# A change to a kernel

A Trainium2 kernel in raw Bass. Each change is traced through the code before it is run; then its result is given, and at the end why.

## The inputs

From the reference program:

~~~python
kernel_name = 'mk_conv_seq_d2_conv_nchw128_r2_e094ff'
~~~

The reference program's inputs, by name, type and shape:

~~~text
x: float32 [32, 64, 56, 56]
L0_conv_w1: float32 [64, 64, 3, 3]
L0_conv_gamma1: float32 [64]
L0_conv_beta1: float32 [64]
L0_conv_w2: float32 [64, 64, 3, 3]
L0_conv_gamma2: float32 [64]
L0_conv_beta2: float32 [64]
L1_conv_a: float32 [64]
L1_conv_b: float32 [64]
L1_conv_alpha_table: float32 [32, 8]
L1_conv_mix: float32 [64, 8]
L1_conv_id_gain: float32 [64]
L1_conv_bias: float32 [64]
~~~

## The kernel

This version passes the check below. Parts that the changes do not touch are left out, as marked.

~~~python
from contextlib import ExitStack
import concourse.bass as bass
from concourse import mybir
F32 = mybir.dt.float32
F16 = mybir.dt.float16
BF16 = mybir.dt.bfloat16
I32 = mybir.dt.int32
U16 = mybir.dt.uint16
ALU = mybir.AluOpType
ACT = mybir.ActivationFunctionType
AX = mybir.AxisListType
N, C, H, W = 32, 64, 56, 56
P = 2 * C
PAIRS = N // 2
PX = H * W
TAPS = 9
CENTRE = 4
TAP_PARTS = ((CENTRE, 0), *((tap, part) for tap in range(TAPS) if tap != CENTRE for part in range(2)), (CENTRE, 1))
ROWS = 7
TILE = ROWS * W
TILES = 4
BANDS = 2
BAND = H // BANDS
EARLY_TILES = 2
EARLY_ROWS = ((0, 15), (27, 43))
LATE_ROWS = ((15, 27), (43, H))
BAND_PIECES = ((0, 8), (8, 15), (15, BAND))
HB = BAND + 2
COUNTS = 2 * TILES
BANK = 512
EPS = 1e-5
SPLIT = 64.0
K = 32
R = 8
CHUNK = PX // 2
CHUNKS = 2 * PAIRS
SUB = CHUNK // 4
QUADS = 4
TABLES = 5
STEPS = 16
CENTRES = STEPS + 1
ANCHORS = CENTRES // 2 + 1
KNOTS = K + 2
T_NEAR, T_FAR, T_SQ, T_LIN, T_VAL = range(TABLES)
EDGE_QUADS = (0, 1)
MIDDLE_QUADS = (2, 3)
QUAD_ORDER = MIDDLE_QUADS + EDGE_QUADS
QUADS_OF = (QUAD_ORDER, QUAD_ORDER, EDGE_QUADS, EDGE_QUADS, EDGE_QUADS)
GROUP = 32
LIN = 6
AHEAD = 4
SHIFT = 192.0
POINT = 2.0 ** 25
TOP = 33 * POINT - 128
WIDEN = 256.0
# ... lines 56 to 59 left out
def wait_past(eng, sem, count):
    if not isinstance(count, int) or count > 0:
        eng.wait_ge(sem, count)
def in_front(eng, value):
    number = value if not hasattr(value, "offset") else value.offset * 4
    if not isinstance(number, int):
        eng.to_reg(number)
    return value
def step_at(q, g):
    return 2 * (4 * (q % 2) + g) + (q in MIDDLE_QUADS)
def convolutions(nc, sem, keep, wts, par_dram, mix_t, alpha_t, x, y1, y2):
    with ExitStack() as ctx:
        def sb(name, shape, dt=F32):
            return ctx.enter_context(nc.sbuf_tensor(name, shape, dt))
# ... lines 74 to 86 left out
        tmp = sb("tmp", [P, 8])
        raw = [sb(f"w_raw{n}", [P, TAPS * C]) for n in range(2)]
        below = [sb(f"w_below{n}", [P, TAPS * C]) for n in range(2)]
        signs = [sb(f"w_signs{n}", [P, TAPS * C]) for n in range(2)]
        row_scale = sb("row_scale", [P, 2])
        mix_sb = sb("mix_sb", [R, P])
        mix_by_group = sb("mix_by_group", [R, 2, P])
        alpha_sb = sb("alpha_sb", [R, K])
        ident4 = sb("ident4", [P, GROUP])
        ctl = sb("ctl", [P, 3, K + 4])
        amax = sb("amax", [P, 3])
        inv = sb("inv", [P, 3])
        bend = sb("bend", [P, 3, KNOTS + 1])
        coef = sb("coef", [P, 3, TABLES, CENTRES])
        step = sb("step", [P, 3, TABLES, STEPS])
        halves = sb("halves", [P, TABLES])
        dsel = sb("dsel", [P, 2, TABLES, QUADS])
        dhi16 = sb("dhi16", [P, 2, TABLES, QUADS], F16)
        dhi = sb("dhi", [P, 2, TABLES, QUADS])
        dlo = sb("dlo", [P, 2, TABLES, QUADS])
        acc = ctx.enter_context(nc.psum_tensor("acc", [P, 2 * TILES, BANK], F32))
        ps_mean = acc[:, 0, TILE:TILE + 2]
        ps_small = acc[:, 2 * TILES - 1, TILE:BANK]
        par, cst, thr = keep["par"], keep["cst"], keep["thr"]
# ... lines 111 to 113 left out
        small_loaded = sem("small_loaded")
# ... lines 115 to 118 left out
        early_hi = sem("early_hi_done")
        early_lo = sem("early_lo_done")
        halo_hi = sem("halo_hi_done")
        halo_lo = sem("halo_lo_done")
        w_chain = sem("w_chain")
        w_ready = sem("first_weights_ready")
        second_weights_ready = sem("second_weights_ready")
        pool_chain = sem("pool_chain")
        averaging_ready = sem("averaging_ready")
        table_ready = sem("table_ready")
        table_copied = sem("table_copied")
        tile_begun = sem("tile_begun")
        steps_ready = sem("steps_ready")
        chain = sem("table_chain")
        normed = sem("normed")
        band_hi = sem("first_band_hi_done")
        band_lo = sem("first_band_lo_done")
        halo_chain = sem("halo_chain")
        bn_plain_ready = sem("bn_plain_ready")
# ... lines 138 to 150 left out
        def inner(t, first, end):
            return rows(t, first, end)
        def rows(t, first, end):
            return t[:, :].rearrange("p (h w) -> p h w", h=H)[:, first:end, :]
        def pieces(g, conv):
            if isinstance(g, int) and g == 0:
                return [(True, first, end) for first, end in EARLY_ROWS] + [(False, first, end) for first, end in LATE_ROWS]
            return [(False, 0, H)]
        def split_up(g, conv):
            return isinstance(g, int) and g == conv * PAIRS
        def late(g):
            return g + 2
        def lo_late(g, conv):
            return g + 2 if conv == 0 else PAIRS + 1 + 2 * (g - PAIRS + 1)
        def bands(t):
            return t[:, :].rearrange("p (r h w) -> p r h w", r=2, h=HB)
        def band_inner(t):
            return bands(t)[:, :, 1:1 + BAND, :]
        def halo_row(t, band):
            own = slice(band * C, (band + 1) * C)
            row = HB - 1 if band == 0 else 0
            return bands(t)[own, :, row, :]
        def halo_of(t, band):
            return t[band * C:(band + 1) * C, :].rearrange("p (r w) -> p r w", r=2)
        def rounds(eng, conv, body):
            first, last = conv * half_rounds, (conv + 1) * half_rounds - 1
            body(first, first)
            with eng.Fori(first + 1, last) as i:
                body(i, None)
            body(last, last)
        def is_last(n):
            return n in (half_rounds - 1, 2 * half_rounds - 1)
        @block.sync
        def _(sp):
            for first, end in EARLY_ROWS:
                sp.dma_start(xin[0][:, first * W:end * W], x[0][:, first * W:end * W]).then_inc(early_loaded, 16)
            for first, end in LATE_ROWS:
                sp.dma_start(xin[0][:, first * W:end * W], x[0][:, first * W:end * W]).then_inc(late_loaded, 16)
            sp.dma_start(xin[1][:, :], x[1]).then_inc(loaded[1], 16)
            for half in range(2):
                sp.dma_start(raw[1][half * C:(half + 1) * C, :], wts[1]).then_inc(w_loaded[1], 16)
                sp.dma_start(par[half * C:(half + 1) * C, :], par_dram).then_inc(small_loaded, 16)
                sp.dma_start(mix_sb[:, half * C:(half + 1) * C], mix_t).then_inc(small_loaded, 16)
                for g in range(4):
                    sp.dma_start(mix_by_group[:, half, g * GROUP:(g + 1) * GROUP],
                                 mix_t[:, half * GROUP:(half + 1) * GROUP]).then_inc(small_loaded, 16)
            sp.dma_start(alpha_sb[:, :], alpha_t).then_inc(small_loaded, 16)
            def halo_rows(t):
                images = t.rearrange("(h c) (r x) -> h c r x", h=BANDS, r=2)
                return images[1][:, :, 0:W], images[0][:, :, CHUNK - W:CHUNK]
            def load(g, b, conv):
                if conv == 0:
                    parts = [(xin[b][:, :], x[g])]
                else:
                    below, above = halo_rows(y1[g - PAIRS])
                    parts = [(xin[b][:, :], y1[g - PAIRS]), (halo_of(halo[b], 0), below), (halo_of(halo[b], 1), above)]
                return [(to, in_front(sp, frm)) for to, frm in parts]
            def body(i, n, dst, conv):
# ... lines 209 to 216 left out
                def load_after(g, b):
                    following = load(g + 2, b, conv)
                    used = in_front(sp, lo_late(g, conv))
                    sp.wait_ge(lo_done, used)
                    for to, frm in following:
                        sp.dma_start(to, frm).then_inc(loaded[b], 16)
                def store(g, b):
                    place = in_front(sp, dst[g - base])
                    done = in_front(sp, 2 * g + 2)
                    sp.wait_ge(evacuated, done)
                    sp.dma_start(place, yout[b][:, :]).then_inc(stored[b], 16)
# ... lines 228 to 234 left out
                for b in range(2):
                    if n == half_rounds - 1:
                        sp.wait_ge(lo_done, lo_late(2 * i + b, 0))
                        sp.wait_ge(stored[b], 16)
                        for to, frm in load(PAIRS + b, b, 1):
                            sp.dma_start(to, frm).then_inc(loaded[b], 16)
                    if b == 0 and is_last(n):
                        store(2 * i + 1, 1)
# ... lines 243 to 247 left out
        def _(pool):
            done = [0]
            def link(ins):
                done[0] += 1
                ins.then_inc(pool_chain, 1)
                pool.wait_ge(pool_chain, done[0])
            link(pool.memset(avg[:, :], 0.0))
            for base in (0, -C, C):
                link(pool.affine_select(out=avg[:, :], in_=avg[:, :], compare_op=ALU.not_equal, fill=0.5,
                                        base=base, pattern=[[-1, P]], channel_multiplier=1))
            pool.memset(tmp[:, 7:8], 0.0).then_inc(averaging_ready, 1)
            link(pool.memset(keep["ident"][:, :], 0.0))
            link(pool.affine_select(out=keep["ident"][:, :], in_=keep["ident"][:, :], compare_op=ALU.not_equal, fill=1.0,
                                    base=0, pattern=[[-1, P]], channel_multiplier=1))
            link(pool.memset(ident4[:, :], 0.0))
            for g in range(4):
                link(pool.affine_select(out=ident4[:, :], in_=ident4[:, :], compare_op=ALU.not_equal, fill=1.0,
                                        base=-g * GROUP, pattern=[[-1, GROUP]], channel_multiplier=1))
            link(pool.memset(cst[:, CELL_B:CELL_B + 1], SHIFT - 0.5 + 2.0 ** -10))
            link(pool.memset(cst[:, MINUS_1:MINUS_1 + 1], -1.0))
            for q in range(QUADS):
                for g in range(4):
                    above = SHIFT + 2 * (step_at(q, g) + 1)
                    link(pool.memset(thr[g * GROUP:(g + 1) * GROUP, q:q + 1],
                                     0.5 - above if q in EDGE_QUADS else above))
                    link(pool.memset(keep["above"][g * GROUP:(g + 1) * GROUP, q:q + 1], above))
            pool.wait_ge(w_loaded[1], 32)
            link(pool.tensor_scalar(below[1][:, :], raw[1][:, :], 0.0, None, ALU.is_lt))
            link(pool.tensor_scalar(signs[1][:, :], raw[1][:, :], 0.0, None, ALU.is_gt))
            link(pool.tensor_tensor(signs[1][:, :], signs[1][:, :], below[1][:, :], ALU.subtract))
            pool.wait_ge(w_chain, 2)
            for part in range(2):
                pool.tensor_scalar(w[1][part][:, :], signs[1][:, :], row_scale[:, part:part + 1],
                                   None, ALU.mult).then_inc(second_weights_ready, 1)
            pool.wait_ge(steps_ready, 1)
            for t in range(TABLES):
                for half in range(2):
                    for q in range(QUADS):
                        for part, d in enumerate((dhi, dlo)):
                            link(pool.tensor_scalar(keep["diag"][part][:, half, t, q, :], ident4[:, :],
                                                    d[:, half, t, q:q + 1], None, ALU.mult))
            keep["diag_ready"] = (pool_chain, done[0])
        def x_bands(b, first, end):
            return xin[b][:, :].rearrange("p (r h w) -> p r h w", r=2, h=BAND)[:, :, first:end]
        def split_bands(b, part, first, end):
            return band_inner(band_split[b][part])[:, :, first:end]
        @block.scalar
        def _(act):
# ... lines 296 to 310 left out
            def normalise(b, i):
                act.wait_ge(loaded[b], 16 * (half_rounds - 1 + b) + 48 * (i - half_rounds + 1))
                act.activation(xin[b][:, :], xin[b][:, :], ACT.Relu, bias=cst[:, BN1_B:BN1_B + 1],
                               scale=cst[:, BN1_S:BN1_S + 1]).then_inc(normed, 1)
# ... lines 315 to 339 left out
            def evacuate(g, b, i, conv, normalise_next):
                wait_past(act, stored[b], 16 * i)
                wait_past(act, counted, COUNTS * (g - 1))
                for part in range(2):
                    if isinstance(g, int) and g % PAIRS == PAIRS - 1:
                        act.wait_ge(counted, COUNTS * g + 4 * part + 4)
                    act.wait_ge(tile_done, TILES * g + 2 * part + 2)
                    act.activation(yout[b][:, :].rearrange("p (r k x) -> p k r x", r=2, k=TILES)[:, 2 * part:2 * part + 2],
                                   acc[:, 4 * part:4 * part + 4, 0:TILE].rearrange("p (k r) x -> p k r x", r=2),
                                   ACT.Copy).then_inc(evacuated, 1)
                    if part == 0 and normalise_next:
                        normalise(b, i + 1)
            def convolve(conv):
                start = conv * half_rounds
                hi_parts(2 * start, 0, start, conv)
                def body(i, n):
                    hi_parts(2 * i + 1, 1, i, conv)
                    evacuate(2 * i, 0, i, conv, conv == 1 and not is_last(n))
                    if not is_last(n):
                        hi_parts(2 * i + 2, 0, i + 1, conv)
                    evacuate(2 * i + 1, 1, i, conv, conv == 1 and not is_last(n))
                rounds(act, conv, body)
                act.wait_ge(var_ready, conv + 1)
                act.activation(tmp[:, 2:3], tmp[:, 1:2], ACT.Sqrt).then_inc(root_ready, 1)
                act.wait_ge(bn_ready, conv + 1)
            for half in range(2):
                act.dma_start(raw[0][half * C:(half + 1) * C, :], wts[0]).then_inc(w_loaded[0], 16)
            act.wait_ge(w_chain, 1)
            act.activation(tmp[:, 5:6], row_scale[:, 0:1], ACT.Sqrt)
# ... lines 369 to 371 left out
        def _(dve):
            count = {w_chain: 0, chain: 0, tail: 0}
            def link(ins, of):
                count[of] += 1
                ins.then_inc(of, 1)
                dve.wait_ge(of, count[of])
# ... lines 378 to 383 left out
            for part in range(2):
                dve.tensor_scalar(w[0][part][:, :], signs[0][:, :], row_scale[:, part:part + 1],
                                  None, ALU.mult).then_inc(w_ready, 1)
            def lo_parts(g, b, conv):
                if conv == 1:
# ... lines 389 to 397 left out
                    dve.wait_ge(halo_chain, 2 * so_far + 1)
                    dve.tensor_scalar(halo[b][:, :], halo[b][:, :], 0.0, None, ALU.max).then_inc(halo_chain, 1)
                    dve.wait_ge(halo_chain, 2 * so_far + 2)
                    if not (isinstance(g, int) and g < PAIRS + 2):
# ... lines 402 to 428 left out
                for early, first, end in pieces(g, conv):
# ... lines 430 to 435 left out
                    dve.scalar_tensor_tensor(out=inner(split[b][1], first, end), in0=inner(split[b][0], first, end),
                                             scalar=-SPLIT, in1=rows(xin[b], first, end), op0=ALU.mult,
                                             op1=ALU.add).then_inc(early_lo if early else lo_done, 1)
            def take_last_stats(g, base):
                for t in range(COUNTS):
                    k, r = divmod(t, 2)
                    dve.wait_ge(tile_done, TILES * g + k + 1)
                    dve.bn_stats(stats[:, COUNTS * (g - base) + t, :], acc[:, 2 * k + r, 0:TILE]).then_inc(counted, 1)
            def scaled_parameters():
                link(dve.tensor_scalar(par_hi[:, :], par[:, GAMMA1:BETA1 + 1], 1.0 / SPLIT, None, ALU.mult), chain)
            def most_of_stats(conv):
                dve.wait_ge(counted, (conv * PAIRS + PAIRS - 1) * COUNTS)
                link(dve.bn_aggr(most[:, :], stats[:, 0:(PAIRS - 1) * COUNTS, :]), tail)
                link(dve.tensor_scalar(most_scaled[:, :], most[:, :], 1 - 1 / PAIRS, None, ALU.mult), tail)
                link(dve.tensor_scalar(most_scaled[:, 1:2], most_scaled[:, 1:2], EPS, None, ALU.add), tail)
            def take_stats(g, b, base):
                for t in range(COUNTS):
                    part, r, k = t // 4, t // 2 % 2, t // 4 * 2 + t % 2
                    dve.wait_ge(evacuated, 2 * g + 1 + part)
                    own = slice((r * TILES + k) * TILE, (r * TILES + k + 1) * TILE)
                    dve.bn_stats(stats[:, bass.ds(COUNTS * (g - base) + t, 1), :], yout[b][:, own]).then_inc(counted, 1)
            def copy_table():
                dve.wait_ge(table_ready, 1)
                dve.tensor_copy(ctl[:, :, 2:K + 2],
                                ps_small[:, 0:3 * K].rearrange("p (l k) -> p l k", l=3)).then_inc(table_copied, 1)
            def normalised_tables():
                def col(c):
                    return cst[:, c:c + 1]
# ... lines 464 to 475 left out
                def knots(t, first, count, by):
                    return t[:, :, first:first + by * (count - 1) + 1:by]
# ... lines 478 to 498 left out
            def steps():
                for l in range(3):
                    link(dve.tensor_tensor(step[:, l, :, :], coef[:, l, :, 1:CENTRES], coef[:, l, :, 0:STEPS],
                                           ALU.subtract), chain)
                    signed = step[:, l, :, 0:STEPS:2]
                    link(dve.tensor_scalar(signed, signed, 0.5, None, ALU.mult), chain)
                signed = step[:, 0, :, 0:STEPS:2]
                link(dve.tensor_reduce(halves[:, :], signed, AX.X, ALU.add), chain)
                link(dve.tensor_copy(keep["plain"][:, :], coef[:, 0, :, 0]), chain)
                link(dve.tensor_tensor(keep["first"][:, :], keep["plain"][:, :], halves[:, :], ALU.add), chain)
                for half in range(2):
                    for g in range(4):
                        own = slice(g * GROUP, (g + 1) * GROUP)
                        for odd, quads in enumerate((EDGE_QUADS, MIDDLE_QUADS)):
                            link(dve.tensor_copy(dsel[own, half, :, quads[0]:quads[1] + 1],
                                                 step[own, 1 + half, :, 2 * g + odd:STEPS:8]), chain)
                link(dve.tensor_copy(dhi16[:, :, :, :], dsel[:, :, :, :]), chain)
                link(dve.tensor_copy(dhi[:, :, :, :], dhi16[:, :, :, :]), chain)
                dve.tensor_tensor(dlo[:, :, :, :], dsel[:, :, :, :], dhi[:, :, :, :],
                                  ALU.subtract).then_inc(steps_ready, 1)
            def position_constants():
                def col(c):
                    return cst[:, c:c + 1]
                half_k = (K - 1) / 2
                link(dve.tensor_scalar(col(U_S), par[:, SP_A:SP_A + 1], half_k * POINT, None, ALU.mult), chain)
# ... lines 524 to 532 left out
            def position_bias():
                def col(c):
                    return cst[:, c:c + 1]
                dve.wait_ge(bn_ready, 2)
                link(dve.scalar_tensor_tensor(out=col(U_B), in0=col(U_S), scalar=col(BN2_B), in1=col(U_FLOOR),
                                              op0=ALU.mult, op1=ALU.add), tail)
# ... lines 539 to 593 left out
                        coefficients()
                    if n == half_rounds:
                        position_constants()
                rounds(dve, conv, body)
                norm(conv, s, gamma)
            position_bias()
        @block.tensor
        def _(pe):
            def spline_tables():
                pe.wait_ge(small_loaded, 13 * 16)
                pe.wait_ge(evacuated, 2)
                for l, mix in enumerate((mix_sb[:, :], mix_by_group[:, 0, :], mix_by_group[:, 1, :])):
                    mm = pe.matmul(ps_small[:, l * K:(l + 1) * K], mix, alpha_sb[:, :], start=True, stop=True)
                mm.then_inc(table_ready, 1)
            def taps(b, weights, conv, k, parts):
                for tap, part in TAP_PARTS:
                    if part not in parts:
                        continue
                    dy, dx = tap // 3 - 1, tap % 3 - 1
# ... lines 613 to 629 left out
                def begin(k):
                    wait_past(pe, evacuated, 2 * (g - 1) + 1 + (k >= 2))
                    pe.sem_inc(tile_begun, 1)
# ... lines 633 to 680 left out
            for conv in range(2):
                def body(i, n):
                    for b in range(2):
                        conv_pair(2 * i + b, b, w[conv], conv)
# ... lines 685 to 689 left out
                pe.wait_ge(evacuated, 2 * (conv + 1) * PAIRS - 1)
                pe.matmul(ps_mean, avg[:, :], mv[:, :], start=True, stop=True).then_inc(mean_ready, 1)
def spline(nc, sem, keep, y2, x, out):
    with ExitStack() as ctx:
        def sb(name, shape, dt=F32):
            return ctx.enter_context(nc.sbuf_tensor(name, shape, dt))
# ... lines 696 to 698 left out
            edge_mask[s] = [sb(f"edge_mask{s}{q}", [P, 4, CHUNK], BF16) for q in range(len(EDGE_QUADS))]
            if s == 1:
                cell = [sb(f"cell{b}", [P, CHUNK], BF16) for b in range(2)]
        cell4 = [sb(f"cell4{b}", [P, 4, CHUNK], BF16) for b in range(2)]
        middle_mask = [sb(f"middle_mask{q}", [P, 4, CHUNK], BF16) for q in range(len(MIDDLE_QUADS))]
        offset = [sb(f"offset{b}", [P, CHUNK], I32) for b in range(2)]
        poly = [sb(f"poly{b}", [P, CHUNK]) for b in range(2)]
        far = [sb(f"far{b}", [P, CHUNK]) for b in range(2)]
        far_sq = sb("far_sq", [P, CHUNK])
        dist_sq = sb("dist_sq", [P, CHUNK])
        tab = [ctx.enter_context(nc.psum_tensor(f"tab{s}", [P, 4, BANK], F32)) for s in range(2)]
        cst, par, thr, first = keep["cst"], keep["par"], keep["thr"], keep["first"]
        y_loaded, x_loaded = keep["y_loaded"], keep["x_loaded"]
        copied = [sem(f"cell_copied{b}") for b in range(2)]
        stored = [sem(f"out_stored{b}") for b in range(LIN)]
        x_added = sem("x_added")
        far_added = sem("far_part_added")
        scaled = sem("scaled")
        sum_ready = sem("sum_ready")
# ... lines 718 to 744 left out
        def cc(c):
            return cst[:, c:c + 1]
        def quarters(t):
            return t[:, :].rearrange("p (q x) -> p q x", q=4)
        def summed(c, t):
            return tab[(c + t) % 2][:, :, 0:SUB]
        def mask_of(c, q):
            return edge_mask[c % 2][EDGE_QUADS.index(q)] if q in EDGE_QUADS else middle_mask[MIDDLE_QUADS.index(q)]
        def dve_masks(c):
            return len(QUAD_ORDER) + c * len(MIDDLE_QUADS) if c >= 0 else 0
        def edge_masks(c):
            return max(c, 0) * len(EDGE_QUADS)
        def used(c, t):
            return TABLES * c + t + 1
        def image_half(t, c):
            return t[c // 2][:, (c % 2) * CHUNK:(c % 2 + 1) * CHUNK]
        def lin_of(c):
            return lin[c % LIN]
        def copies(c):
            return 256 * (c // 2 + c % 2)
        def half(t, h):
            return t[:, h * 2 * SUB:(h + 1) * 2 * SUB]
        def spread_half(h, s):
            return (cell4[0][:, 2 * s:2 * s + 2, h * 2 * SUB:(h + 1) * 2 * SUB].rearrange("p j (u x) -> p j u x", u=2),
                    tab[s][:, :, 0:SUB].rearrange("p (j u) x -> p j u x", u=2))
        def conv_buffers_free(eng):
            for b in range(2):
                eng.wait_ge(keep["y_stored"][b], 16 * PAIRS)
        @block.sync
        def _(sp):
            def load(c):
                if c < LIN:
                    sp.wait_ge(sum_ready, AHEAD)
                wait_past(sp, stored[c % LIN], 16 * (c // LIN))
                sp.dma_start(lin_of(c)[:, :], image_half(y2, c)).then_inc(y_loaded[c % LIN], 16)
            def spread(c):
                sp.wait_ge(cell_ready, c + 1)
                wait_past(sp, mask_ready, dve_masks(c - 2))
                wait_past(sp, sign_mask_ready, edge_masks(c - 2))
                for g in range(4):
                    for j in range(4):
                        sp.dma_start(cell4[c % 2][g * GROUP:(g + 1) * GROUP, j, :],
                                     cell[c % 2][j * GROUP:(j + 1) * GROUP, :]).then_inc(copied[c % 2], 16)
            def store(c):
                sp.wait_ge(whole, c + 1)
                sp.dma_start(image_half(out, c), lin_of(c)[:, :]).then_inc(stored[c % LIN], 16)
            conv_buffers_free(sp)
            spread(1)
            for c in range(CHUNKS):
                if c + 4 < CHUNKS:
                    load(c + 4)
                if c + 2 < CHUNKS:
                    spread(c + 2)
                if c > 0:
                    store(c - 1)
            dst, c = image_half(out, CHUNKS - 1), CHUNKS - 1
            for half in range(2):
                own = slice(half * 2 * SUB, (half + 1) * 2 * SUB)
                sp.wait_ge(whole, CHUNKS + 2 * half + 1)
                sp.dma_start(dst[:, own], lin_of(c)[:, own]).then_inc(stored[c % LIN], 16)
            for b in range(LIN):
                sp.wait_ge(stored[b], 16 * (len(range(b, CHUNKS, LIN)) + (b == c % LIN)))
        @block.gpsimd
        def _(pool):
            def add_x(c):
                pool.wait_ge(scaled, c - AHEAD + 1)
                pool.dma_start(lin_of(c)[:, :], image_half(x, c), accum_op=ALU.add).then_inc(x_added, 16)
            def add_far(c):
                pool.wait_ge(far_part_ready, c + 1)
                pool.dma_start(lin_of(c)[:, :], far[c % 2][:, :], accum_op=ALU.add).then_inc(far_added, 16)
            for c in range(CHUNKS):
                if AHEAD <= c + 3 < CHUNKS:
                    add_x(c + 3)
                add_far(c)
        @block.scalar
        def _(act):
            def scale(c):
                act.wait_ge(y_loaded[c % LIN], 16 * (c // LIN + 1))
                act.activation(lin_of(c)[:, :], lin_of(c)[:, :], ACT.Identity, scale=cc(BN2_S)).then_inc(scaled, 1)
            def position(c):
                if c < AHEAD:
                    act.wait_ge(sum_ready, c + 1)
                else:
                    act.wait_ge(x_added, 16 * (c - AHEAD + 1))
                if c >= 2:
                    act.wait_ge(offset_ready, c - 1)
                    act.wait_ge(cell_ready, c - 1)
                act.activation(place[c % 2][:, :], lin_of(c)[:, :], ACT.Identity, bias=cc(U_B),
                               scale=cc(U_S)).then_inc(place_ready, 1)
            def cells(c):
                act.wait_ge(fixed_ready, c + 1)
                if c == 2:
                    act.wait_ge(spread_ready, 4)
                elif c > 2:
                    act.wait_ge(copied[c % 2], copies(c - 2))
                upper = place[c % 2][:, :].bitcast(U16)[:, 1:2 * CHUNK:2]
                act.activation(cell[c % 2][:, :], upper, ACT.Identity, bias=cc(CELL_B),
                               scale=2.0 ** -9).then_inc(cell_ready, 1)
            def position_half(h):
                act.wait_ge(sum_ready if h else sum_half, 1)
                act.activation(half(place[0], h), half(lin_of(0), h), ACT.Identity, bias=cc(U_B),
                               scale=cc(U_S)).then_inc(place_ready if h else place_half, 1)
            def cells_half(h):
                act.wait_ge(fixed_ready if h else fixed_half, 1)
                upper = place[0][:, :].bitcast(U16)[:, h * 4 * SUB + 1:(h + 1) * 4 * SUB:2]
                act.activation(half(cell[0], h), upper, ACT.Identity, bias=cc(CELL_B),
                               scale=2.0 ** -9).then_inc(cell_ready if h else cell_half, 1)
            def take_spread(h, s):
                act.wait_ge(spread_ready, 2 * h + s + 1)
                to, frm = spread_half(h, s)
                act.activation(to, frm, ACT.Copy).then_inc(taken_by_act, 1)
            def distance(c):
                act.wait_ge(offset_ready, c + 1)
                wait_past(act, whole, c - 1)
                act.activation(poly[c % 2][:, :], offset[c % 2][:, :], ACT.Abs, scale=1 / POINT).then_inc(dist_ready, 1)
            def far_distance(c):
                act.wait_ge(dist_ready, c + 1)
                wait_past(act, far_added, 16 * (c - 1))
                act.activation(far[c % 2][:, :], poly[c % 2][:, :], ACT.Relu, bias=cc(MINUS_1)).then_inc(far_ready, 1)
            def far_square(c):
                act.wait_ge(far_ready, c + 1)
                wait_past(act, slope_ready, c)
                act.activation(far_sq[:, :], far[c % 2][:, :], ACT.Square).then_inc(far_sq_ready, 1)
            def distance_square(c):
                act.wait_ge(offset_ready, c + 1)
                if c > 0:
                    act.wait_ge(table_used, used(c - 1, T_SQ))
                act.activation(dist_sq[:, :], offset[c % 2][:, :], ACT.Square, scale=1 / POINT).then_inc(dist_sq_ready, 1)
            def edge(c, q):
                act.wait_ge(copied[c % 2], copies(c))
                wait_past(act, table_ready, TABLES * (c - 1))
                act.activation(mask_of(c, q)[:, :, :], cell4[c % 2][:, :, :], ACT.Sign,
                               bias=thr[:, q:q + 1]).then_inc(sign_mask_ready, 1)
            for h in range(2):
                position_half(h)
# ... lines 880 to 911 left out
        def _(dve):
            def total(c):
                dve.wait_ge(y_loaded[c], 16)
                dve.wait_ge(x_loaded[c], 16)
                y_in, x_in = keep["opening"](c)
                dve.scalar_tensor_tensor(out=lin[c][:, :], in0=y_in[:, :], scalar=cc(BN2_S), in1=x_in[:, :],
                                         op0=ALU.mult, op1=ALU.add).then_inc(sum_ready, 1)
            def total_half(h):
                dve.wait_ge(y_loaded[0], 16)
                dve.wait_ge(x_loaded[0], 16)
                y_in, x_in = keep["opening"](0)
                dve.scalar_tensor_tensor(out=half(lin[0], h), in0=half(y_in, h), scalar=cc(BN2_S), in1=half(x_in, h),
                                         op0=ALU.mult, op1=ALU.add).then_inc(sum_ready if h else sum_half, 1)
            def fixed_half_chunk(h):
                dve.wait_ge(place_ready if h else place_half, 1)
                dve.tensor_scalar(half(place[0], h).bitcast(I32), half(place[0], h), cc(U_LO), cc(U_HI), ALU.max,
                                  ALU.min).then_inc(fixed_ready if h else fixed_half, 1)
            def take_spread(h, s):
                dve.wait_ge(spread_ready, 2 * h + s + 1)
                to, frm = spread_half(h, s)
                dve.tensor_copy(to, frm).then_inc(taken_by_dve, 1)
            def value_constants():
                dve.tensor_scalar(cc(NEG_B2), cc(BN2_B), -1.0, None, ALU.mult).then_inc(constants, 1)
                dve.scalar_tensor_tensor(out=cc(VALUE_B), in0=par[:, ID_GAIN:ID_GAIN + 1], scalar=cc(BN2_B),
                                         in1=par[:, BIAS:BIAS + 1], op0=ALU.mult, op1=ALU.add).then_inc(constants, 1)
                dve.wait_ge(constants, 2)
                for name in ("first", "plain"):
                    base = keep[name][:, T_VAL:T_VAL + 1]
                    dve.scalar_tensor_tensor(out=base, in0=cc(VALUE_B), scalar=cc(INV_AMP), in1=base, op0=ALU.mult,
                                             op1=ALU.add).then_inc(constants, 1)
                dve.wait_ge(constants, 4)
            def linear(c):
                dve.wait_ge(place_ready, c + 1)
                dve.tensor_scalar(lin_of(c)[:, :], lin_of(c)[:, :], cc(NEG_B2),
                                  par[:, ID_GAIN:ID_GAIN + 1], ALU.max, ALU.mult).then_inc(lin_ready, 1)
            def fixed(c):
                dve.wait_ge(place_ready, c + 1)
                dve.tensor_scalar(place[c % 2][:, :].bitcast(I32), place[c % 2][:, :], cc(U_LO), cc(U_HI), ALU.max,
                                  ALU.min).then_inc(fixed_ready, 1)
            def offsets(c):
                dve.wait_ge(fixed_ready, c + 1)
                wait_past(dve, slope_ready, c - 1)
                wait_past(dve, dist_sq_ready, c - 1)
                dve.tensor_scalar(offset[c % 2][:, :], place[c % 2][:, :].bitcast(I32), 5, 5,
                                  ALU.logical_shift_left, ALU.arith_shift_right).then_inc(offset_ready, 1)
            def middle(c, q):
                dve.wait_ge(copied[c % 2], copies(c))
                dve.wait_ge(middle_used, c)
                dve.tensor_scalar(mask_of(c, q)[:, :, :], cell4[c % 2][:, :, :], thr[:, q:q + 1], None,
                                  ALU.is_ge).then_inc(mask_ready, 1)
            def first_masks(h, quads):
                dve.wait_ge(taken_by_act, 2 * h + 1)
                dve.wait_ge(taken_by_dve, 1)
                own = slice(h * 2 * SUB, (h + 1) * 2 * SUB)
                for q in quads:
                    dve.tensor_scalar(mask_of(0, q)[:, :, own], cell4[0][:, :, own], keep["above"][:, q:q + 1],
                                      2.0 if q in EDGE_QUADS else 1.0, ALU.is_ge,
                                      ALU.mult).then_inc(mask_ready if h else mask_half, 1)
            def base(c, t):
                return (keep["plain"] if c == 0 else first)[:, t:t + 1]
            def near_cube(c):
                dve.wait_ge(far_ready, c + 1)
                dve.wait_ge(table_ready, used(c, T_NEAR))
                dve.scalar_tensor_tensor(out=quarters(poly[c % 2]), in0=summed(c, T_NEAR), scalar=base(c, T_NEAR),
                                         in1=quarters(poly[c % 2]), op0=ALU.add, op1=ALU.mult).then_inc(table_used, 1)
            def far_cube(c):
                dve.wait_ge(far_sq_ready, c + 1)
                dve.wait_ge(table_ready, used(c, T_FAR))
                dve.scalar_tensor_tensor(out=quarters(far[c % 2]), in0=summed(c, T_FAR), scalar=base(c, T_FAR),
                                         in1=quarters(far[c % 2]), op0=ALU.add, op1=ALU.mult).then_inc(table_used, 1)
            def far_part(c):
                dve.wait_ge(table_used, used(c, T_FAR))
                dve.wait_ge(lin_ready, c + 1)
                dve.scalar_tensor_tensor(out=far[c % 2][:, :], in0=far[c % 2][:, :], scalar=cc(AMP), in1=far_sq[:, :],
                                         op0=ALU.mult, op1=ALU.mult).then_inc(far_part_ready, 1)
            def square(c):
                dve.wait_ge(dist_sq_ready, c + 1)
                dve.wait_ge(table_ready, used(c, T_SQ))
                dve.scalar_tensor_tensor(out=quarters(poly[c % 2]), in0=summed(c, T_SQ), scalar=base(c, T_SQ),
                                         in1=quarters(dist_sq), op0=ALU.add,
                                         op1=ALU.mult).then_inc(table_used, 1)
            def slope(c):
                dve.wait_ge(far_part_ready, c + 1)
                dve.wait_ge(table_ready, used(c, T_LIN))
                dve.scalar_tensor_tensor(out=quarters(far_sq), in0=summed(c, T_LIN), scalar=base(c, T_LIN),
                                         in1=quarters(offset[c % 2]), op0=ALU.add, op1=ALU.mult).then_inc(table_used, 1)
            def add_slope(c):
                dve.wait_ge(table_used, used(c, T_LIN))
                dve.scalar_tensor_tensor(out=poly[c % 2][:, :], in0=far_sq[:, :], scalar=1 / POINT,
                                         in1=poly[c % 2][:, :], op0=ALU.mult, op1=ALU.add).then_inc(slope_ready, 1)
            def value(c):
                dve.wait_ge(slope_ready, c + 1)
                dve.wait_ge(table_ready, used(c, T_VAL))
                dve.scalar_tensor_tensor(out=quarters(poly[c % 2]), in0=summed(c, T_VAL), scalar=base(c, T_VAL),
                                         in1=quarters(poly[c % 2]), op0=ALU.add, op1=ALU.add).then_inc(table_used, 1)
            def finish(c):
                dve.wait_ge(table_used, used(c, T_VAL))
                dve.wait_ge(far_added, 16 * (c + 1))
                dve.scalar_tensor_tensor(out=lin_of(c)[:, :], in0=poly[c % 2][:, :], scalar=cc(AMP),
                                         in1=lin_of(c)[:, :], op0=ALU.mult, op1=ALU.add).then_inc(whole, 1)
            def closing_quarters():
# ... lines 1013 to 1015 left out
                for sub in range(4):
# ... lines 1017 to 1022 left out
                    dve.scalar_tensor_tensor(out=lin_of(c)[:, own], in0=poly[c % 2][:, own], scalar=cc(AMP),
                                             in1=lin_of(c)[:, own], op0=ALU.mult, op1=ALU.add).then_inc(whole, 1)
            for h in range(2):
                total_half(h)
# ... lines 1027 to 1073 left out
        def _(pe):
            def product(c, t, q, sub):
                for part in range(2):
                    for j in range(4):
                        mm = pe.matmul(tab[(c + t) % 2][j * GROUP:(j + 1) * GROUP, sub, 0:SUB],
                                       keep["diag"][part][:, j % 2, t, q, :],
                                       mask_of(c, q)[:, j, sub * SUB:(sub + 1) * SUB],
                                       start=(q == QUADS_OF[t][0] and part == 0),
                                       stop=(t != T_SQ and q == QUADS_OF[t][-1] and part == 1))
                return mm
            def add_near_part(c, sub):
                for j in range(4):
                    mm = pe.matmul(tab[(c + T_SQ) % 2][j * GROUP:(j + 1) * GROUP, sub, 0:SUB],
                                   keep["ident"][:, j * GROUP:(j + 1) * GROUP],
                                   poly[c % 2][:, sub * SUB:(sub + 1) * SUB], start=False, stop=True)
                return mm
            def spread_cells(h, s):
                pe.wait_ge(cell_ready if h else cell_half, 1)
                if h:
                    pe.wait_ge(taken_by_dve if s else taken_by_act, 1)
                ones = keep["ident"][:, :].bitcast(BF16)
                for j in (2 * s, 2 * s + 1):
                    for u in range(2):
                        for g in range(4):
                            mm = pe.matmul(tab[s][g * GROUP:(g + 1) * GROUP, 2 * (j % 2) + u, 0:SUB],
                                           ones[:, 2 * GROUP * j + 1:2 * GROUP * (j + 1):2],
                                           cell[0][:, (2 * h + u) * SUB:(2 * h + u + 1) * SUB], start=True, stop=True)
                mm.then_inc(spread_ready, 1)
            def first_table():
                for h in range(2):
                    for q in QUAD_ORDER:
                        pe.wait_ge(taken_by_act, 2)
                        pe.wait_ge(mask_ready if h else mask_half, QUAD_ORDER.index(q) + 1)
                        for sub in (2 * h, 2 * h + 1):
                            mm = product(0, T_NEAR, q, sub)
                mm.then_inc(table_ready, 1)
            def wait_for_mask(c, q):
                if q in EDGE_QUADS:
                    pe.wait_ge(sign_mask_ready, edge_masks(c - 1) + EDGE_QUADS.index(q) + 1)
                else:
                    pe.wait_ge(mask_ready, dve_masks(c - 1) + MIDDLE_QUADS.index(q) + 1)
            def table(c, t):
                wait_past(pe, table_used, used(c, t) - 2)
                if c == CHUNKS - 1 and t == T_VAL:
                    for sub in range(4):
                        for q in QUADS_OF[t]:
                            mm = product(c, t, q, sub)
                        mm.then_inc(table_ready, 1)
                    return
                for q in QUADS_OF[t]:
# ... lines 1124 to 1127 left out
                    if t == T_FAR and q == MIDDLE_QUADS[-1]:
                        mm.then_inc(middle_used, 1)
                if t == T_SQ:
                    pe.wait_ge(table_used, used(c, T_NEAR))
                    for sub in range(4):
                        mm = add_near_part(c, sub)
                mm.then_inc(table_ready, 1)
            pe.wait_ge(*keep["diag_ready"])
            for h in range(2):
# ... lines 1137 to 1144 left out
def build(nc, x, w1, w2, par_dram, mix_t, alpha_t, out):
    y1 = nc.dram_tensor("y1_scratch", (PAIRS, P, PX), F32).ap()
    y2 = nc.dram_tensor("y2_scratch", (PAIRS, P, PX), F32).ap()
    x_pairs = x.rearrange("(j a) c h w -> j (a c) (h w)", a=2)
    out_pairs = out.rearrange("(j a) c h w -> j (a c) (h w)", a=2)
    with ExitStack() as ctx:
        def sb(name, shape, dt=F32):
            return ctx.enter_context(nc.sbuf_tensor(name, shape, dt))
        def sem(name):
            return ctx.enter_context(nc.semaphore(name))
        keep = {
            "par": sb("par_sb", [P, N_PAR]),
            "cst": sb("cst", [P, N_CST]),
            "thr": sb("thr", [P, QUADS]),
            "ident": sb("ident", [P, P]),
            "first": sb("first", [P, TABLES]),
            "plain": sb("plain", [P, TABLES]),
            "above": sb("above", [P, QUADS]),
            "zbuf": [sb(f"zbuf{b}", [P, CHUNK]) for b in range(2)],
            "lin": [sb(f"lin{b}", [P, CHUNK]) for b in range(LIN)],
            "y_stored": [sem(f"y_stored{b}") for b in range(2)],
            "y_loaded": [sem(f"y_loaded{b}") for b in range(LIN)],
            "x_loaded": [sem(f"x_loaded_for_sum{b}") for b in range(AHEAD)],
            "diag": [sb(f"diag{i}", [P, 2, TABLES, QUADS, GROUP], F16) for i in range(2)],
        }
        keep["block"] = ctx.enter_context(nc.Block())
        keep["opening"] = lambda c: (keep["zbuf"][c], keep["lin"][c]) if c < 2 else (keep["lin"][c], keep["lin"][LIN + 1 - c])
        convolutions(nc, sem, keep, (w1, w2), par_dram, mix_t, alpha_t, x_pairs, y1, y2)
        spline(nc, sem, keep, y2, x_pairs, out_pairs)
def kernel(x, L0_conv_w1, L0_conv_gamma1, L0_conv_beta1, L0_conv_w2, L0_conv_gamma2, L0_conv_beta2,
           L1_conv_a, L1_conv_b, L1_conv_alpha_table, L1_conv_mix, L1_conv_id_gain, L1_conv_bias):
    import numpy as np
    import concourse.bacc as bacc
    from concourse.bass_utils import run_bass_kernel_spmd
    arrays = {
# ... lines 1180 to 1188 left out
    args = [nc.dram_tensor("in_" + name, a.shape, F32, kind="ExternalInput").ap() for name, a in arrays.items()]
    out = nc.dram_tensor("out", (N, C, H, W), F32, kind="ExternalOutput").ap()
# ... lines 1191 to 1194 left out
~~~

## The check

Each version is built for the chip and then run in the instruction-level simulator with its race detector on. The run must end, and the outputs must be finite and agree with the reference within bounds. A version can fail by a data race, a semaphore race, a deadlock, NaN or inf, wrong values, a read of memory that it has not written, or a refusal by the build. The simulator fills memory that was never written with NaN and refuses most reads of bytes that still belong to an earlier tile.

## Change 1, to the kernel above

~~~diff
--- before.py
+++ after.py
@@ -93,6 +93,9 @@
         mix_by_group = sb("mix_by_group", [R, 2, P])
         alpha_sb = sb("alpha_sb", [R, K])
         ident4 = sb("ident4", [P, GROUP])
+        turn4 = sb("turn4", [P, GROUP])
+        turn = sb("turn", [P, 1])
+        of_group = sb("of_group", [P, 4])
         ctl = sb("ctl", [P, 3, K + 4])
         amax = sb("amax", [P, 3])
         inv = sb("inv", [P, 3])
@@ -125,6 +128,8 @@
         second_weights_ready = sem("second_weights_ready")
         pool_chain = sem("pool_chain")
         averaging_ready = sem("averaging_ready")
+        groups_ready = sem("groups_ready")
+        mix_spread = sem("mix_spread")
         table_ready = sem("table_ready")
         table_copied = sem("table_copied")
         tile_begun = sem("tile_begun")
@@ -191,9 +196,6 @@
                 sp.dma_start(raw[1][half * C:(half + 1) * C, :], wts[1]).then_inc(w_loaded[1], 16)
                 sp.dma_start(par[half * C:(half + 1) * C, :], par_dram).then_inc(small_loaded, 16)
                 sp.dma_start(mix_sb[:, half * C:(half + 1) * C], mix_t).then_inc(small_loaded, 16)
-                for g in range(4):
-                    sp.dma_start(mix_by_group[:, half, g * GROUP:(g + 1) * GROUP],
-                                 mix_t[:, half * GROUP:(half + 1) * GROUP]).then_inc(small_loaded, 16)
             sp.dma_start(alpha_sb[:, :], alpha_t).then_inc(small_loaded, 16)
             def halo_rows(t):
                 images = t.rearrange("(h c) (r x) -> h c r x", h=BANDS, r=2)
@@ -259,18 +261,20 @@
             link(pool.memset(keep["ident"][:, :], 0.0))
             link(pool.affine_select(out=keep["ident"][:, :], in_=keep["ident"][:, :], compare_op=ALU.not_equal, fill=1.0,
                                     base=0, pattern=[[-1, P]], channel_multiplier=1))
+            link(pool.memset(keep["spread"][:, :, :], 0.0))
+            link(pool.affine_select(out=keep["spread"][:, :, :], in_=keep["spread"][:, :, :], compare_op=ALU.not_equal,
+                                    fill=1.0, base=0, pattern=[[-1, P], [0, 4]], channel_multiplier=1))
             link(pool.memset(ident4[:, :], 0.0))
             for g in range(4):
                 link(pool.affine_select(out=ident4[:, :], in_=ident4[:, :], compare_op=ALU.not_equal, fill=1.0,
-                                        base=-g * GROUP, pattern=[[-1, GROUP]], channel_multiplier=1))
+                                        base=-g, pattern=[[-4, GROUP]], channel_multiplier=1))
+            link(pool.memset(turn4[:, :], 0.0))
+            for g in range(1, 4):
+                link(pool.affine_select(out=turn4[:, :], in_=turn4[:, :], compare_op=ALU.not_equal, fill=4.0 * g,
+                                        base=-g, pattern=[[-4, GROUP]], channel_multiplier=1))
+            pool.memset(tmp[:, 6:7], 0.0).then_inc(groups_ready, 1)
             link(pool.memset(cst[:, CELL_B:CELL_B + 1], SHIFT - 0.5 + 2.0 ** -10))
             link(pool.memset(cst[:, MINUS_1:MINUS_1 + 1], -1.0))
-            for q in range(QUADS):
-                for g in range(4):
-                    above = SHIFT + 2 * (step_at(q, g) + 1)
-                    link(pool.memset(thr[g * GROUP:(g + 1) * GROUP, q:q + 1],
-                                     0.5 - above if q in EDGE_QUADS else above))
-                    link(pool.memset(keep["above"][g * GROUP:(g + 1) * GROUP, q:q + 1], above))
             pool.wait_ge(w_loaded[1], 32)
             link(pool.tensor_scalar(below[1][:, :], raw[1][:, :], 0.0, None, ALU.is_lt))
             link(pool.tensor_scalar(signs[1][:, :], raw[1][:, :], 0.0, None, ALU.is_gt))
@@ -506,12 +510,27 @@
                 link(dve.tensor_reduce(halves[:, :], signed, AX.X, ALU.add), chain)
                 link(dve.tensor_copy(keep["plain"][:, :], coef[:, 0, :, 0]), chain)
                 link(dve.tensor_tensor(keep["first"][:, :], keep["plain"][:, :], halves[:, :], ALU.add), chain)
+                dve.wait_ge(groups_ready, 1)
+                link(dve.tensor_reduce(turn[:, :], turn4[:, :], AX.X, ALU.add), chain)
+                for q in range(QUADS):
+                    lowest = SHIFT + 2 * (step_at(q, 0) + 1)
+                    link(dve.tensor_scalar(keep["above"][:, q:q + 1], turn[:, :], lowest, None, ALU.add), chain)
+                    if q in EDGE_QUADS:
+                        link(dve.tensor_scalar(thr[:, q:q + 1], turn[:, :], -1.0, 0.5 - lowest, ALU.mult, ALU.add), chain)
+                    else:
+                        link(dve.tensor_scalar(thr[:, q:q + 1], turn[:, :], lowest, None, ALU.add), chain)
+                for g in range(4):
+                    link(dve.tensor_scalar(of_group[:, g:g + 1], turn[:, :], 4.0 * g, None, ALU.is_equal), chain)
                 for half in range(2):
-                    for g in range(4):
-                        own = slice(g * GROUP, (g + 1) * GROUP)
-                        for odd, quads in enumerate((EDGE_QUADS, MIDDLE_QUADS)):
-                            link(dve.tensor_copy(dsel[own, half, :, quads[0]:quads[1] + 1],
-                                                 step[own, 1 + half, :, 2 * g + odd:STEPS:8]), chain)
+                    for odd, quads in enumerate((EDGE_QUADS, MIDDLE_QUADS)):
+                        to = dsel[:, half, :, quads[0]:quads[1] + 1]
+                        for g in range(4):
+                            frm = step[:, 1 + half, :, 2 * g + odd:STEPS:8]
+                            if g == 0:
+                                link(dve.tensor_scalar(to, frm, of_group[:, g:g + 1], None, ALU.mult), chain)
+                            else:
+                                link(dve.scalar_tensor_tensor(out=to, in0=frm, scalar=of_group[:, g:g + 1], in1=to,
+                                                              op0=ALU.mult, op1=ALU.add), chain)
                 link(dve.tensor_copy(dhi16[:, :, :, :], dsel[:, :, :, :]), chain)
                 link(dve.tensor_copy(dhi[:, :, :, :], dhi16[:, :, :, :]), chain)
                 dve.tensor_tensor(dlo[:, :, :, :], dsel[:, :, :, :], dhi[:, :, :, :],
@@ -600,7 +619,8 @@
         @block.tensor
         def _(pe):
             def spline_tables():
-                pe.wait_ge(small_loaded, 13 * 16)
+                pe.wait_ge(small_loaded, 5 * 16)
+                pe.wait_ge(mix_spread, 8)
                 pe.wait_ge(evacuated, 2)
                 for l, mix in enumerate((mix_sb[:, :], mix_by_group[:, 0, :], mix_by_group[:, 1, :])):
                     mm = pe.matmul(ps_small[:, l * K:(l + 1) * K], mix, alpha_sb[:, :], start=True, stop=True)
@@ -705,7 +725,7 @@
         poly = [sb(f"poly{b}", [P, CHUNK]) for b in range(2)]
         far = [sb(f"far{b}", [P, CHUNK]) for b in range(2)]
         far_sq = sb("far_sq", [P, CHUNK])
-        dist_sq = sb("dist_sq", [P, CHUNK])
+        dist_sq = keep["dist_sq"]
         tab = [ctx.enter_context(nc.psum_tensor(f"tab{s}", [P, 4, BANK], F32)) for s in range(2)]
         cst, par, thr, first = keep["cst"], keep["par"], keep["thr"], keep["first"]
         y_loaded, x_loaded = keep["y_loaded"], keep["x_loaded"]
@@ -781,9 +801,10 @@
                 sp.wait_ge(cell_ready, c + 1)
                 wait_past(sp, mask_ready, dve_masks(c - 2))
                 wait_past(sp, sign_mask_ready, edge_masks(c - 2))
-                for g in range(4):
-                    for j in range(4):
-                        sp.dma_start(cell4[c % 2][g * GROUP:(g + 1) * GROUP, j, :],
+                for turn in range(4):
+                    for g in range(4):
+                        j = (g + turn) % 4
+                        sp.dma_start(cell4[c % 2][g:P:4, j, :],
                                      cell[c % 2][j * GROUP:(j + 1) * GROUP, :]).then_inc(copied[c % 2], 16)
             def store(c):
                 sp.wait_ge(whole, c + 1)
@@ -1091,13 +1112,11 @@
                 pe.wait_ge(cell_ready if h else cell_half, 1)
                 if h:
                     pe.wait_ge(taken_by_dve if s else taken_by_act, 1)
-                ones = keep["ident"][:, :].bitcast(BF16)
                 for j in (2 * s, 2 * s + 1):
                     for u in range(2):
-                        for g in range(4):
-                            mm = pe.matmul(tab[s][g * GROUP:(g + 1) * GROUP, 2 * (j % 2) + u, 0:SUB],
-                                           ones[:, 2 * GROUP * j + 1:2 * GROUP * (j + 1):2],
-                                           cell[0][:, (2 * h + u) * SUB:(2 * h + u + 1) * SUB], start=True, stop=True)
+                        mm = pe.matmul(tab[s][:, 2 * (j % 2) + u, 0:SUB],
+                                       keep["spread"][:, j * GROUP:(j + 1) * GROUP, :],
+                                       cell[0][:, (2 * h + u) * SUB:(2 * h + u + 1) * SUB], start=True, stop=True)
                 mm.then_inc(spread_ready, 1)
             def first_table():
                 for h in range(2):
@@ -1157,6 +1176,7 @@
             "cst": sb("cst", [P, N_CST]),
             "thr": sb("thr", [P, QUADS]),
             "ident": sb("ident", [P, P]),
+            "dist_sq": sb("dist_sq", [P, CHUNK]),
             "first": sb("first", [P, TABLES]),
             "plain": sb("plain", [P, TABLES]),
             "above": sb("above", [P, QUADS]),
@@ -1167,6 +1187,7 @@
             "x_loaded": [sem(f"x_loaded_for_sum{b}") for b in range(AHEAD)],
             "diag": [sb(f"diag{i}", [P, 2, TABLES, QUADS, GROUP], F16) for i in range(2)],
         }
+        keep["spread"] = keep["dist_sq"][:, 0:2 * P].bitcast(BF16).rearrange("p (k g) -> p k g", g=4)
         keep["block"] = ctx.enter_context(nc.Block())
         keep["opening"] = lambda c: (keep["zbuf"][c], keep["lin"][c]) if c < 2 else (keep["lin"][c], keep["lin"][LIN + 1 - c])
         convolutions(nc, sem, keep, (w1, w2), par_dram, mix_t, alpha_t, x_pairs, y1, y2)
~~~

### Trace

1. Hunks in order.
 - SBUF `turn4` [128,32], `turn` [128,1], `of_group` [128,4] are added.
 - Semaphores `groups_ready` and `mix_spread` are created.
 - SP: the eight `mix_by_group` loads (2 halves × 4 groups) are dropped.
 - Pool: `keep["spread"]` is filled, `ident4` is interleaved, `turn4` is filled, `groups_ready` is incremented by a memset of `tmp[:, 6:7]`, and the memsets of `thr` and `above` go.
 - DVE `steps()`: it makes `turn`, `above`, `thr`, `of_group` and `dsel` arithmetically.
 - PE `spline_tables`: the wait on `small_loaded` becomes 5*16, and a wait `mix_spread >= 8` is added.
 - `dist_sq` moves into `keep`, and `spread` is a BF16 view of its first 256 words.
 - SP `spread(c)`: destinations become `cell4[c % 2][g:P:4, j, :]`.
 - PE `spread_cells`: one 128-column matmul replaces four 32-column ones.

2. The SP loads on `small_loaded`. Before: per half, one `par`, one `mix_sb` and four `mix_by_group`, so 2*6 = 12, plus `alpha_sb` = 13, which matches `13 * 16`. After: 2*2 + 1 = 5, which matches `5 * 16`. The full count 80 needs every one of the five to land, so sharing the semaphore is harmless here. This closes.

3. Who writes `mix_by_group` now? The only writers printed were the eight `sp.dma_start(mix_by_group[:, half, ...], ...)`, and the diff deletes them. `spline_tables` still reads `mix_by_group[:, 0, :]` and `mix_by_group[:, 1, :]` as stationary operands for l = 1 and 2. No added line writes the tensor. The shape of the new wait, 8, equals 2 halves × 4 groups, as though eight single-increment copies on a compute engine were meant to make it out of something on chip. No such eight instructions are among the added lines: Pool gains `spread`, `ident4`, `turn4` and one `tmp` memset; DVE gains only the work in `steps()`; ACT gains nothing.

4. Who increments `mix_spread`? Its occurrences in the diff are `mix_spread = sem("mix_spread")` and `pe.wait_ge(mix_spread, 8)`. Could an omitted line hold the increment? Omitted lines are those that the change does not touch. The Python name `mix_spread` is bound for the first time by this diff, inside `convolutions`, so an old line naming it would have failed in the passing version. The semaphore is not stored in `keep` nor in any list over which an older loop runs. Its value therefore stays 0 and the wait for 8 cannot be met.

5. Does PE reach that wait? The call of `spline_tables` lies in the left-out PE lines. Its result is consumed, though: `copy_table` does `dve.wait_ge(table_ready, 1)`, and the only increment of that `table_ready` in `convolutions` is `mm.then_inc(table_ready, 1)` at the end of `spline_tables`. The wait ahead of it in `spline_tables` is satisfiable: `small_loaded` reaches 80. PE then stops. It can issue no later matmul, `tile_done` stops, and ACT's `evacuate` stops. DVE stops on `tile_done` or `table_ready`. The run cannot end.

6. Pool's additions. Each new memset and select of `spread` and `turn4` goes through `link`, which waits on `pool_chain` for the running count, so `turn4` is complete before the memset of `tmp[:, 6:7]` increments `groups_ready`. DVE waits `groups_ready >= 1` before `tensor_reduce(turn...)`. `keep["diag_ready"]` takes `done[0]` at the end of the chain, so the added links only raise that number, and it also covers `spread` for PE. Whether column 6 of `tmp` is used elsewhere is in left-out lines; no printed line uses it.

7. Values of `turn4`. The select fills where p - g - 4k == 0, value 4g, so at p = 4k+g the row sum is 4g. For p = 0, 5 and 127: 0, 4 and 12. Formerly `above = SHIFT + 2 * (step_at(q, g) + 1)`, where `step_at` rises by 2 per g, so `above` rises by 4 per g. `lowest + turn` agrees, and for edges `-turn + 0.5 - lowest` agrees. The group is now p % 4 instead of p // 32, consistently with `ident4`.

8. `dsel`. `of_group[:, g]` is 1 where turn equals 4g. g = 0 writes all partitions with a product, so nothing unwritten is read; g = 1..3 add in place, each after a `chain` wait. The scalars are [P,1] operands from SBUF starting at partition 0, as the tensors do, so both SBUF inputs share a start quadrant. This holds.

9. Cells layout. The DMA puts `cell[32j+k]` on partition 4k+g of `cell4[.., j, :]`. The 16 (turn, g) iterations give each (g, j) once, since j = (g+turn) % 4; the increment total stays 16*16 = 256 as `copies` expects. `g:P:4` steps partitions in dim 0, where the Trainium skill's DMA page says the DGE takes partitions from. The matmul with `spread[:, 32j:32j+32, :]` has column index 4k+g and a one where partition equals 32j+k, so it gives the same layout. Its 392-column fp32 output fits in one bank.

10. `spread` aliasing `dist_sq`. 256 fp32 words give 512 BF16 = 128*4, so the view has the right size. Is there a hazard with ACT's `distance_square(0)`, which writes `dist_sq` after only `offset_ready >= 1`? PE reads `spread` until `spread_ready` reaches 4. ACT's order of `take_spread` calls against `distance_square(0)` is in left-out lines, so this stays open. It lies after the convolutions and is never reached.

11. Space. `dist_sq` adds 6272 bytes per partition during the convolutions, and the new small tiles add 128 + 4 + 16. The convolutions' total cannot be formed with the split tensors' declarations left out; `spline` holds the same bytes as before. Nothing printed shows a refusal.

12. Weighing. The step 4 finding is certain on every schedule: eight loads were removed, their replacement producer is absent, and the wait for it is kept. The never-written `mix_by_group` of step 3 would be read only after that wait, so NaN or an unwritten read cannot come first. The possible aliasing race of step 10 lies later still. The forecast is a hang, with PE held on `mix_spread >= 8`.

Verdict before the run: it deadlocks (chance of passing: 2 in 100).

### Result

The version deadlocked.

~~~text
DeadlockException: Deadlock detected!
simulate(): machine quiescent with 31 timeline(s) still parked — deadlock:
  core 0 I-1988: parked on SemWait { wait: SyncWait { sync_type: semaphore, id: 129, ant_name: Some("mix_spread"), wait_mode: sem_ge_imm, wait_value: Some(8), wait_reg: None }, receive_overhead_ns: 12 }
  core 0 I-321: parked on SemWait { wait: SyncWait { sync_type: semaphore, id: 133, ant_name: Some("steps_ready"), wait_mode: sem_ge_imm, wait_value: Some(1), wait_reg: None }, receive_overhead_ns: 35 }
  core 0 I-505: parked on SemWait { wait: SyncWait { sync_type: semaphore, id: 142, ant_name: Some("tile_done"), wait_mode: sem_ge_imm, wait_value: Some(6), wait_reg: None }, receive_overhead_ns: 8 }
[cut]
~~~

## Trying a fix

Steps 3 and 4 found this: I-1988 is parked on mix_spread at wait value 8. The repair owes eight interleaved copies from mix_sb into mix_by_group, each incrementing mix_spread. Pool suits: its early chain needs only SP's loads. The printed message is cut after I-505.

~~~diff
--- before.py
+++ after.py
@@ -276,4 +276,9 @@
             link(pool.memset(cst[:, CELL_B:CELL_B + 1], SHIFT - 0.5 + 2.0 ** -10))
             link(pool.memset(cst[:, MINUS_1:MINUS_1 + 1], -1.0))
+            pool.wait_ge(small_loaded, 5 * 16)
+            for half in range(2):
+                for g in range(4):
+                    pool.tensor_copy(mix_by_group[:, half, g:P:4],
+                                     mix_sb[:, half * GROUP:(half + 1) * GROUP]).then_inc(mix_spread, 1)
             pool.wait_ge(w_loaded[1], 32)
             link(pool.tensor_scalar(below[1][:, :], raw[1][:, :], 0.0, None, ALU.is_lt))
~~~

The eight copies fill 2 × 128 columns, column 4k+g taking channel 32·half+k, which matches ident4 and turn. They wait for all five small loads, and SP issues those without waiting on Pool, so no cycle arises; PE's wait counts all eight. diag_ready is unaffected. The remaining risks are the spread and dist_sq sharing of step 10, whose ACT order is left out, and any left-out wait on small_loaded above 80. Both look unlikely. Chance of passing: 87 in 100.

The patched version passed the check.

The run ended and passed, so PE's wait for 8 is met and `mix_by_group` holds right values; it was not run on a chip. The patch cures the fault, as the counted copies write what PE reads, and takes back no part of the change. Pool's work on the second weights now also waits for the five small loads. That no left-out wait on `small_loaded` exceeds 80 was a guess, which the pass bears out.

## Why change 1 failed

The rule comes from code and message: a `wait_ge` for a value above 0 on a semaphore that nothing increments never passes. Before the change `spline_tables` waited only on `small_loaded` and `evacuated`, and the eight loads that filled `mix_by_group` raised `small_loaded` themselves. A chip would hang too, since the Trainium skill's page on debugging hangs lists unsatisfiable semaphore waits as a cause; not run.

The trace in hindsight. The forecast was right. Step 4 decided it, with step 3 giving the missing producer.

Two wordings are false. Step 3 says "Pool gains `spread`, `ident4`, `turn4`": the `ident4` memset and its four selects already stood, and only `base` and `pattern` changed. Step 12 says "the wait for it is kept": `pe.wait_ge(mix_spread, 8)` is added by this change.

Step 6 looks only at the added links. Six come in, but the 32 links of the `thr` and `above` memsets go, so the final `done[0]` falls by 26. PE's wait takes that same number, so nothing turns on it.

Step 5 left the call of `spline_tables` to unprinted lines; I-1988 shows it is reached. Step 10 left open the order of PE's reads of `spread` and ACT's write of `dist_sq`, and step 11 left space open. The patched version has the same aliasing and tiles, and the check found neither race nor refusal. The chip is not run.

To carry over. When a change adds a wait on a semaphore, find the instructions that increment it and count their increments against the waited value. Where the change also removes loads, find the instructions that now write their buffer.
